# A change to a kernel

A Trainium2 kernel in raw Bass. Each change is traced through the code before it is run; then its result is given, and at the end why.

## The inputs

From the reference program:

~~~python
kernel_name = 'mk_gnn_resnorm_d1_gnn_r8_c74cbb'
_drawn_inputs = setup_inputs
def setup_inputs(seed: int=0):
    np.random.seed(seed)
    _w = jnp.asarray
    def _rec_inputs():
        import jax
        import jax.numpy as jnp
        _gk = jax.random.key(seed)
        x = -0.0003713 + 1 * jax.random.normal(jax.random.fold_in(_gk, 1), (6250, 256), jnp.float32)
        src = jax.random.randint(jax.random.fold_in(_gk, 2), (100000,), 0, 6250, jnp.int32)
        dst = jnp.minimum((6250 * jax.random.uniform(jax.random.fold_in(_gk, 3), (100000,)) ** 2.0).astype(jnp.int32), 49999)
        _o = jnp.argsort(dst, stable=True)
        src = src[_o]
        dst = dst[_o]
        edge_attr_64 = 0.000189758 + 1.00013 * jax.random.normal(jax.random.fold_in(_gk, 12), (100000, 64), jnp.float32)
        return (x, src, dst, edge_attr_64)
    x, src, dst, edge_attr_64 = _rec_inputs()
    def _L0_gnn_setup():
        import jax, jax.numpy as jnp
        import numpy as np
        N_NODES = 6250
        N_EDGES = 100000
        NODE_IN = 256
        EDGE_OUT = 64
        GLOBAL_IN = 128
        NODE_OUT = 256
        HIDDEN = 512
        N_GRAPHS = 64
        key = jax.random.key(seed)
        ks = jax.random.split(key, 8)
        x = jax.random.normal(ks[0], (N_NODES, NODE_IN), dtype=jnp.float32)
        edge_index = jax.random.randint(ks[1], (2, N_EDGES), 0, N_NODES, dtype=jnp.int64)
        edge_attr = jax.random.normal(ks[2], (N_EDGES, EDGE_OUT), dtype=jnp.float32)
        u = jax.random.normal(ks[3], (N_GRAPHS, GLOBAL_IN), dtype=jnp.float32)
        batch = jnp.sort(jax.random.randint(ks[4], (N_NODES,), 0, N_GRAPHS, dtype=jnp.int64))
        in_dim = NODE_IN + EDGE_OUT + GLOBAL_IN
        b1s = 1.0 / np.sqrt(in_dim)
        b2s = 1.0 / np.sqrt(HIDDEN)
        W1 = jax.random.uniform(ks[5], (in_dim, HIDDEN), dtype=jnp.float32, minval=-b1s, maxval=b1s)
        b1 = jnp.zeros((HIDDEN,), dtype=jnp.float32)
        W2 = jax.random.uniform(ks[6], (HIDDEN, NODE_OUT), dtype=jnp.float32, minval=-b2s, maxval=b2s)
        b2 = jnp.zeros((NODE_OUT,), dtype=jnp.float32)
        return {'x': x, 'edge_index': edge_index, 'edge_attr': edge_attr, 'u': u, 'batch': batch, 'W1': W1, 'b1': b1, 'W2': W2, 'b2': b2}
    _L0_gnn_all = _L0_gnn_setup()
    _L0_gnn_in = {k: v for k, v in _L0_gnn_all.items() if k in ('u', 'W1', 'b1', 'W2', 'b2')}
    del _L0_gnn_all
    return {'x': x, 'src': src, 'dst': dst, 'edge_attr_64': edge_attr_64, 'L0_gnn_u': _L0_gnn_in['u'], 'L0_gnn_W1': _L0_gnn_in['W1'], 'L0_gnn_b1': _L0_gnn_in['b1'], 'L0_gnn_W2': _L0_gnn_in['W2'], 'L0_gnn_b2': _L0_gnn_in['b2']}
def setup_inputs(seed=0):
    import zlib
    import numpy as np
    out = dict(_drawn_inputs(seed))
    spreads = {'L0_gnn_b1': (0.0, 0.1), 'L0_gnn_b2': (0.0, 0.1)}
    factors = {}
    for name, (base, spread) in spreads.items():
        noise = np.random.default_rng([zlib.crc32(name.encode()), seed]).standard_normal(out[name].shape)
        drawn = base * np.exp(spread * noise) if base else spread * noise
        out[name] = jnp.asarray(drawn.astype(out[name].dtype))
    for name, factor in factors.items():
        out[name] = (out[name] * factor).astype(out[name].dtype)
    return out
~~~

## The kernel

This version passes the check below. Parts that the changes do not touch are left out, as marked.

~~~python
from contextlib import ExitStack
import concourse.bass as bass
from concourse import mybir
F32 = mybir.dt.float32
F32R = mybir.dt.float32r
BF16 = mybir.dt.bfloat16
I16 = mybir.dt.int16
I32 = mybir.dt.int32
U32 = mybir.dt.uint32
U16 = mybir.dt.uint16
U8 = mybir.dt.uint8
ALU = mybir.AluOpType
ACT = mybir.ActivationFunctionType
AX = mybir.AxisListType
P = 128
NODES, DIM = 6250, 256
EDGES, FEAT = 100000, 64
HID = 512
EPS = 1e-5
NP = 125
COLS = NODES // NP
BUCKETS = COLS // 2
ROW = FEAT + 1
XPART = 112
KX = DIM // P
# ... lines 26 to 36 left out
BATCHES = CHUNKS * CB
# ... lines 38 to 40 left out
SLOTS = GROUP
assert (BT * P + BUCKETS * (GROUP - 1)) // GROUP <= P
MOST_GROUPS = (BT * P + BUCKETS * (GROUP - 1)) // GROUP
# ... lines 44 to 47 left out
LAST_EDGES = [sum(P if t < FULL - (CHUNKS - 1) * CT else PART_ROWS if t == FULL - (CHUNKS - 1) * CT else 0
                  for t in range(s, CT, CB)) for s in range(CB)]
MOST_ROWS = (CHUNKS - 1) * CB * MOST_GROUPS + sum((n + BUCKETS * (GROUP - 1)) // GROUP for n in LAST_EDGES)
SUPERS = (MOST_ROWS + BUCKETS * (P - 1)) // P
SUPER_PAIRS = -(-SUPERS // 2)
ZERO_SUPER = 2 * SUPER_PAIRS
TRASH = (ZERO_SUPER + 2) * P
TRASH_SLOTS = CB
ZTRASH = TRASH + TRASH_SLOTS * P
CLEARS = BUCKETS + 1
SORT_ROWS = ZTRASH + CLEARS * P
SPARE = P - MOST_GROUPS
SPARE_FROM = MOST_GROUPS // 32 * 32
SUPER_COLS = -(-SUPERS // P)
PLACES = SLOTS * MOST_GROUPS
PERM = -(-(BT * PLACES + SPARE) // 4) * 4
# ... lines 64 to 70 stand in the diff
assert 0 < CLEAR_LAST <= CLEAR_BATCHES
FAR = 1.0e6
FAR_ROW = 65000.0
BIN = BUCKETS * CT
TILE_BIN = BUCKETS * CB
BANK_COLS = 512 // ROW
PAIR_BANKS = -(-BUCKETS // BANK_COLS)
BANKS = 2 * PAIR_BANKS
PSUM_BUFS = 3
PAIR_BUFS = 8
HOT_BUFS = 4
BODY = 2 * PAIR_BUFS
UNUSED = 512 - (BUCKETS - (PAIR_BANKS - 1) * BANK_COLS) * ROW
FILLERS = 17
SUP_TURNS = SUPER_PAIRS // PAIR_BUFS
PLACES_AT_ONCE = 4
assert 2 * SUPER_PAIRS - SUP_TURNS * BODY <= PLACES_AT_ONCE
ACT_SLOT = SLOTS - 1
ACT_OF = 4
ACT_TURN = BODY // ACT_OF * (ACT_OF - 1)
def act_slots(k):
    return k // ACT_OF * (ACT_OF - 1) + min(k % ACT_OF, ACT_OF - 1)
TURN = 3
TURNS = CHUNKS // TURN
assert CHUNKS == TURNS * TURN + 2
# ... lines 96 to 102 stand in the diff
X_PIECES = COLS // X_COLS
X_PIECE = X_COLS * DIM
B2_AHEAD = 3
Z_BUFS = 3
assert X_PIECES * X_COLS == COLS and X_COLS % 2 == 0 and X_COLS // 2 >= B2_AHEAD
STEPS = COLS // 2
PAIR = 10
PAIRS = STEPS // PAIR
NW = 2 * NP
def build(nc, x, src, attr, u, w1, b1, w2, b2, out):
    sorted_rows = nc.dram_tensor("sorted_rows", [SORT_ROWS, GROW], BF16, kind="Internal").ap()
    first_d = nc.dram_tensor("first_d", [BATCHES, E1], U8, kind="Internal").ap()
    jump_d = nc.dram_tensor("jump_d", [BATCHES, E1], U16, kind="Internal").ap()
    clear_d = nc.dram_tensor("clear_d", [CLEARS * P], U32, kind="Internal").ap()
    where_d = nc.dram_tensor("where_d", [2, SUPER_COLS * P], I32, kind="Internal").ap()
    src_main = src[0:FULL * P].rearrange("(p t) -> p t", p=P)
# ... lines 119 to 123 left out
    with ctx:
        def sb(name, shape, dt=F32):
            return ctx.enter_context(nc.sbuf_tensor(name, shape, dt))
        def edge_sb(name, shape, dt=F32):
            return edge_ctx.enter_context(nc.sbuf_tensor(name, shape, dt))
        def pb(name, shape, dt=F32):
            return ctx.enter_context(nc.psum_tensor(name, shape, dt))
        def sem(name):
            return ctx.enter_context(nc.semaphore(name))
        where_row = sb("where_row", [1, 2 * SUPER_COLS * P], I32)
        ident = sb("ident", [P, P])
        b2_all = sb("b2_all", [P, DIM])
# ... lines 136 to 145 left out
        weights_z = sb("weights_z", [P, HID + KH * DIM])
        w1e_raw = weights_z[:, KH * DIM:KH * DIM + HID]
        w2_raw = weights_z[:, 0:KH * DIM]
# ... lines 149 to 153 left out
        x_stage = [edge_sb(f"x_stage{a}", [P, DIM]) for a in range(TURN)]
# ... lines 155 to 160 left out
        picked = edge_sb("picked", [P, SOON])
        node_at = edge_sb("node_at", [P, TILES])
        idx = edge_sb("idx", [P, BATCHES], U32)
        zidx = edge_sb("zidx", [P, CLEARS], U32)
# ... lines 165 to 170 left out
        payload = [payload_all[:, s * GROW // 2:(s + 1) * GROW // 2].bitcast(BF16) for s in range(CB)]
        lane_i = edge_sb("lane_i", [P, 1], I32)
        lane = edge_sb("lane", [P, 2])
        trash_i = edge_sb("trash_i", [P, BATCHES], I32)
        trash = edge_sb("trash", [P, BATCHES])
        ztrash_i = edge_sb("ztrash_i", [P, CLEARS], I32)
        ztrash = edge_sb("ztrash", [P, CLEARS])
        super_i = edge_sb("super_i", [P, SUPER_COLS], I32)
        super_f = edge_sb("super_f", [P, SUPER_COLS])
        one_chunk = edge_sb("one_chunk", [P, 2 * CHUNKS - 1], BF16)
        groups_b = edge_sb("groups_b", [P, CB, BUCKETS], BF16)
        first_b = edge_sb("first_b", [P, BUCKETS, CB], BF16)
        first_u = edge_sb("first_u", [P, CB, E1], U8)
        total = edge_sb("total", [P, BUCKETS])
        supers = edge_sb("supers", [P, BUCKETS])
        sscan = [edge_sb(f"sscan{a}", [P, E1]) for a in range(2)]
# ... lines 187 to 192 stand in the diff
        column = edge_sb("column", [P, SUPER_COLS])
        beyond = edge_sb("beyond", [P, SUPER_COLS])
        where = edge_sb("where", [P, 2, SUPER_COLS], I32)
        chosen = edge_sb("chosen", [P, SOON * E1])
        edge_ctx.close()
        def plane(a, h):
            return attr_buf[a][:, h * PLANE_AT:h * PLANE_AT + CT * PITCH[h]].rearrange("p (t f) -> p t f", f=PITCH[h])
        def parts(a, t):
            halves = attr_buf[a][:, :].bitcast(BF16)
            return bass.AP(halves.tensor, 2 * t * FEAT + 1,
                           [list(halves.ap[0]), [2 * (PLANE_AT + 2 * t), 3], [2, PLANE]])
        H_AT = (COLS * KH * NP * 4 - CHUNKS * BIN * 2) // 4
        in_bucket = pre[:, H_AT:COLS * KH * NP].bitcast(BF16)
        def scratch(at, n):
            return perm_all[:, at * TILES:at * TILES + n]
        src_i = scratch(0, TILES).bitcast(I32)
# ... lines 209 to 218 left out
        x_first = early(HID, X_FIRST * DIM)
        first = pre[:, H_AT - BATCHES * E1 // 4:H_AT].bitcast(U8)
        jumps_at = H_AT - BATCHES * E1 // 4 - BATCHES * E1 // 2
        jumps = pre[:, jumps_at:jumps_at + BATCHES * E1 // 2].bitcast(U16)
        assert all((c + X_FIRST + 1) * KH * NP <= jumps_at + (SOON + (c - 1) * LOOK) * E1 // 2 for c in range(1, LOOKS + 1))
        assert (LOOKS + X_FIRST + 1) * KH * NP <= H_AT - BATCHES * E1 // 4
        made_at = EARLY + HID + X_FIRST * DIM
# ... lines 226 to 228 left out
        scan = [making(TILE_BIN + k * CB * E1, CB * E1).rearrange("p (s b) -> p s b", s=CB) for k in range(2)]
        running = making(TILE_BIN + 2 * CB * E1, CB * E1).rearrange("p (s b) -> p s b", s=CB)
        row_of = making(TILE_BIN + 3 * CB * E1, CB * (1 + E1)).rearrange("p (s b) -> p s b", s=CB)
        assert made_at + TILE_BIN + 3 * CB * E1 + CB * (1 + E1) <= jumps_at
        assert MOST_GROUPS < 256 and SORT_ROWS < FAR_ROW < 65536
        xs = sb("xs", [P, COLS * DIM])
        z = [weights_z[:, b * 2 * DIM:(b + 1) * 2 * DIM] for b in range(Z_BUFS)]
        assert Z_BUFS * 2 * DIM == HID + KH * DIM
        w2r = [sb(f"w2_{part}", [P, KH * DIM], F32R) for part in ("high", "low")]
# ... lines 238 to 253 left out
        before_p = bank(1, CB * BUCKETS).rearrange("p (s b) -> p s b", s=CB)
        total_p = bank(2, BUCKETS)
# ... lines 256 to 262 left out
        table_p = [bank(k, min(BANK_COLS, BUCKETS - k // 2 * BANK_COLS) * ROW) for k in range(BANKS)]
        unused_p = bank(BANKS - 1, UNUSED, 512 - UNUSED)
        h_p = [ps[:, 2 * b * 512:(2 * b + 2) * 512] for b in range(2)]
        y_p = [bank(4 + b) for b in range(2)]
        aggt_p = [bank(6 + b, NW) for b in range(2)]
        s_fill = sem("s_fill")
        s_const = sem("s_const")
        s_clear = sem("s_clear")
        s_src = sem("s_src")
        s_node = sem("s_node")
        s_bucket = sem("s_bucket")
        s_count = sem("s_count")
        s_group = sem("s_group")
        s_prefix = sem("s_prefix")
        s_place = sem("s_place")
        s_place_out = sem("s_place_out")
        s_place_in = [sem(f"s_place_in{k}") for k in range(2)]
# ... lines 280 to 285 stand in the diff
        s_where_out = sem("s_where_out")
        s_where_in = sem("s_where_in")
        s_zero_super = sem("s_zero_super")
        s_clear_out = sem("s_clear_out")
        s_clear_in = sem("s_clear_in")
        s_w = sem("s_w")
        s_b1 = sem("s_b1")
        s_b2 = sem("s_b2")
        s_bias_p = sem("s_bias_p")
        s_bias = sem("s_bias")
        s_attr = [sem(f"s_attr{a}") for a in range(TURN)]
        s_rest = sem("s_rest")
        s_low = sem("s_low")
        s_aux = sem("s_aux")
        s_rank_p = sem("s_rank_p")
        s_pos = sem("s_pos")
# ... lines 302 to 305 left out
        s_spare = sem("s_spare")
# ... lines 307 to 346 left out
        CONSTS = 18 + SLOTS
# ... lines 348 to 350 left out
        def _(sp):
# ... lines 352 to 359 left out
            def load_x(a, c):
                for lo, hi in ((0, XPART), (XPART, NP)):
                    sp.dma_start(x_stage[a][lo:hi, :], x_v[lo:hi, bass.ds(c * DIM + X_FIRST * DIM, DIM)]
                                 ).then_inc(s_x[a], 16)
            sp.dma_start(w1x[:, :, :], w1[0:DIM, :].rearrange("(k p) n -> p k n", p=P)).then_inc(s_first_x, 16)
            for lo, hi in ((0, XPART), (XPART, NP)):
                sp.dma_start(x_first[lo:hi, :], x_v[lo:hi, 0:X_FIRST * DIM]).then_inc(s_first_x, 16)
            sp.dma_start(w1u, w1[DIM + FEAT:DIM + FEAT + P, :]).then_inc(s_w, 16)
# ... lines 368 to 372 left out
            sp.dma_start(b2_all[:, :], b2.partition_broadcast(P)).then_inc(s_b2, 16)
            for a in range(TURN):
                load_x(a, a)
            sp.wait_ge(s_clear, 1)
            for k in range(2):
                sp.dma_start(sorted_rows[(ZERO_SUPER + k) * P:(ZERO_SUPER + k + 1) * P, :], zero_rows[:, :]
                             ).then_inc(s_zero_super, 16)
            sp.wait_ge(s_place, 2)
            sp.dma_start(first_d.rearrange("(c s) b -> c (s b)", s=CB),
                         first_u[0:CHUNKS, :, :].rearrange("c s b -> c (s b)")).then_inc(s_place_out, 16)
            sp.wait_ge(s_place, 3)
            sp.dma_start(jump_d.rearrange("(c s) b -> c (s b)", s=CB),
                         jump[0:CHUNKS, :, :].rearrange("c s b -> c (s b)")).then_inc(s_place_out, 16)
            sp.wait_ge(s_place_out, 2 * 16)
            first_row = first_d.rearrange("j b -> (j b)")
            jump_row = jump_d.rearrange("j b -> (j b)")
# ... lines 389 to 395 stand in the diff
            sp.dma_start(idx[MOST_GROUPS:P - 1, SOON:BATCHES],
                         clear_d[0:whole].rearrange("(p j) -> p j", p=SPARE - 1)).then_inc(s_clear_in, 16)
            sp.dma_start(idx[P - 1:P, SOON:SOON + CLEAR_LAST], clear_d[whole:CLEARS * P].unsqueeze(0)
                         ).then_inc(s_clear_in, 16)
            sp.dma_start(idx[P - 1:P, SOON + CLEAR_LAST:BATCHES], trash_i[P - 1:P, SOON + CLEAR_LAST:BATCHES].bitcast(U32)
                         ).then_inc(s_clear_in, 16)
            def turn(m):
                for a in range(TURN):
                    sp.wait_ge(s_sorted, m * (TURN * CB) + (a * CB - (TURN - 1) * CB + PERM_FREE))
                    load_attr(a, m * TURN + a)
                    sp.wait_ge(s_xt_p, m * TURN + (a - TURN + 1 + X_FIRST))
                    load_x(a, m * TURN + a)
            with sp.Fori(1, 3) as m:
                turn(m)
            for half in range(2):
                turn(3 + half)
                sp.dma_start(w1e_raw[half * FEAT:(half + 1) * FEAT, :], w1[DIM:DIM + FEAT, :]).then_inc(s_w2, 16)
            for k in range(KH):
                turn(5 + k)
                sp.dma_start(w2_raw[:, k * DIM:(k + 1) * DIM], w2[k * P:(k + 1) * P, :]).then_inc(s_w2, 16)
# ... lines 416 to 459 left out
            def store_step(g, b):
                sp.wait_ge(s_out, g * 2 + 2)
                for lo, hi in ((0, XPART), (XPART, NP)):
                    sp.dma_start(out_v[lo:hi, bass.ds(g * (2 * DIM), 2 * DIM)],
# ... lines 464 to 469 left out
        def _(pool):
            nc.gpsimd.memset(src_i[:, FULL:TILES], 0).then_inc(s_fill, 1)
            nc.gpsimd.memset(ones[:, :], 1.0).then_inc(s_const, 1)
            nc.gpsimd.memset(tri[:, :], 1.0).then_inc(s_const, 1)
            nc.gpsimd.memset(tri_strict[:, :], 1.0).then_inc(s_const, 1)
            nc.gpsimd.memset(ident[:, :], 0.0).then_inc(s_const, 1)
            pool.wait_ge(s_const, 4)
            nc.gpsimd.affine_select(out=tri[:, :], in_=tri[:, :], compare_op=ALU.is_ge, fill=0.0,
                                    base=0, pattern=[[1, P]], channel_multiplier=-1).then_inc(s_const, 1)
            nc.gpsimd.affine_select(out=tri_strict[:, :], in_=tri_strict[:, :], compare_op=ALU.is_ge, fill=0.0,
                                    base=-1, pattern=[[1, P]], channel_multiplier=-1).then_inc(s_const, 1)
            nc.gpsimd.affine_select(out=ident[:, :], in_=ident[:, :], compare_op=ALU.not_equal, fill=1.0,
                                    base=0, pattern=[[-1, P]], channel_multiplier=1).then_inc(s_const, 1)
            nc.gpsimd.memset(one_chunk[:, :], 0.0).then_inc(s_const, 1)
            pool.wait_ge(s_const, 8)
            nc.gpsimd.affine_select(out=tri[:, :], in_=tri[:, :], compare_op=ALU.not_equal, fill=-float(OWN),
                                    base=0, pattern=[[-1, P]], channel_multiplier=1).then_inc(s_const, 1)
            nc.gpsimd.memset(one_chunk[:, CHUNKS - 1:CHUNKS], 1.0).then_inc(s_const, 1)
            nc.gpsimd.memset(group_size[:, :], 0.0).then_inc(s_const, 1)
            nc.gpsimd.memset(zeros[:, :], 0.0).then_inc(s_const, 1)
            nc.gpsimd.memset(eps_col[:, :], EPS).then_inc(s_const, 1)
            nc.gpsimd.iota(lane_i[:, :], pattern=[[0, 1]], base=0, channel_multiplier=1).then_inc(s_const, 1)
            nc.gpsimd.iota(trash_i[:, :].rearrange("p (a s) -> p a s", s=TRASH_SLOTS),
                           pattern=[[0, BATCHES // TRASH_SLOTS], [P, TRASH_SLOTS]], base=TRASH,
                           channel_multiplier=1).then_inc(s_const, 1)
            nc.gpsimd.iota(ztrash_i[:, :], pattern=[[P, CLEARS]], base=ZTRASH, channel_multiplier=1).then_inc(s_const, 1)
            nc.gpsimd.iota(super_i[:, :], pattern=[[1, SUPER_COLS]], base=0, channel_multiplier=SUPER_COLS).then_inc(s_const, 1)
            for r in range(SLOTS):
                nc.gpsimd.iota(place_of[:, r * MOST_GROUPS:(r + 1) * MOST_GROUPS], pattern=[[GROUP, MOST_GROUPS]], base=r - OWN,
                               channel_multiplier=0).then_inc(s_const, 1)
            nc.gpsimd.iota(node_of[:, :], pattern=[[1, 2 * P]], base=1, channel_multiplier=0).then_inc(s_const, 1)
            nc.gpsimd.memset(zero_rows[:, :], 0.0).then_inc(s_clear, 1)
# ... lines 502 to 507 stand in the diff
                    nc.gpsimd.memset(plane(a, h)[:, :, FEAT:PLANE], 0.0).then_inc(s_clear, 1)
            pool.wait_ge(s_clear, 2 + 3 * TURN)
            for a in range(TURN):
                nc.gpsimd.memset(plane(a, 2)[:, :, FEAT:FEAT + 1], 1.0).then_inc(s_clear, 1)
# ... lines 512 to 526 stand in the diff
                    in_=payload[s][:, :], in_offset=None).then_inc(s_sent[s], 16)
            pool.wait_ge(s_w2, (2 + KH) * 16)
            for high, whole in ((w1er[0], w1e_raw[:, :]), (w2r[0], w2_raw[:, :])):
                nc.gpsimd.tensor_copy(high[:, :], whole).then_inc(s_w_hi, 1)
            nc.gpsimd.memset(w1er[1][:, :].bitcast(F32), 0.0).then_inc(s_w_hi, 1)
            for n, (low, whole, high) in enumerate(((w1er[1][0:FEAT, :], w1e_raw[0:FEAT, :], w1er[0][0:FEAT, :]),
                                                    (w2r[1][:, :], w2_raw[:, :], w2r[0][:, :]))):
                pool.wait_ge(s_w_hi, 3)
                nc.gpsimd.tensor_tensor(low, whole, high.bitcast(F32), ALU.subtract).then_inc(s_w_lo, 1)
            pool.wait_ge(s_b2, 16)
            def add_b2(g):
                if g % (X_COLS // 2) == 0:
                    pool.wait_ge(s_xs[g // (X_COLS // 2)], 2 * 16)
                for c in range(2 * g, 2 * g + 2):
                    column_x = xs[0:NP, c * DIM:(c + 1) * DIM]
                    nc.gpsimd.tensor_tensor(column_x, column_x, b2_all[0:NP, :], ALU.add).then_inc(s_xb, 1)
            for g in range(B2_AHEAD):
                add_b2(g)
            def low_hidden(g, b):
                for c in range(2):
                    at, end = c * KH * NP, (c + 1) * KH * NP
                    pool.wait_ge(s_relu, g * 2 + c + 1)
                    nc.gpsimd.tensor_tensor(h_r[b][1][:, at:end], pre[:, g * KH * NW + at:g * KH * NW + end],
                                            h_r[b][0][:, at:end].bitcast(F32), ALU.subtract).then_inc(s_h_lo, 1)
# ... lines 551 to 556 left out
        def _(act):
# ... lines 558 to 567 left out
            def save_xt(d, a, b=0):
                act.wait_ge(s_xt_p, d + 1)
                nc.scalar.copy(xt[a][:, :, :], xt_p[b].rearrange("p (k n) -> p k n", n=NP)).then_inc(s_xt, 1)
# ... lines 571 to 573 left out
                for k in range(KH):
                    last = nc.scalar.activation(pre[:, bass.ds(d * (KH * NP) + k * NP, NP)], pre_p[b][:, k * NP:(k + 1) * NP],
                                                ACT.Identity, bias=hid_bias[:, k:k + 1])
                last.then_inc(s_pre, 1)
            def chunk(c, a, first=False, ahead=True):
                for s in range(CB):
                    if s == CB - 2:
                        if first:
                            save_xt(c + X_FIRST, a)
                            save_pre(c + X_FIRST)
                        save_xt(c + (1 + X_FIRST), (a + 1) % TURN)
                        if not first:
                            save_pre(c + X_FIRST)
                    evacuate(c, s, first)
                    if s == 1 and ahead:
                        node_column((a + 1) % TURN, c + 1)
# ... lines 590 to 602 stand in the diff
            save_pre(X_FIRST - 1)
            act.wait_ge(s_node, 10)
            act.wait_ge(s_clear, 2 + 4 * TURN)
            node_column(0, 0)
            act.wait_ge(s_spare, 1)
            for a in range(TURN):
                chunk(a, a, first=(a == 0))
            with act.Fori(1, TURNS) as m:
                for a in range(TURN):
                    chunk(m * TURN + a, a)
            chunk(CHUNKS - 2, 0)
            chunk(CHUNKS - 1, 1, ahead=False)
            for n in range(1, X_LAST):
                d = COLS - X_LAST + n
                save_xt(d, d % TURN, n % 2)
                save_pre(d - 1, (n - 1) % 2)
# ... lines 619 to 653 left out
            def normalize(g, b):
                act.wait_ge(s_shift, g + 1)
                whole = z[g % Z_BUFS]
                for c in range(2):
                    nc.scalar.activation(whole[0:NP, c * DIM:(c + 1) * DIM], whole[0:NP, c * DIM:(c + 1) * DIM],
# ... lines 659 to 675 left out
        def _(pe):
            pe.sem_inc(s_sorted, PERM_FREE)
            pe.sem_inc(s_pre, 1)
            def transpose_x(d, x_rows, b=0):
                for k in range(KX):
                    last = nc.tensor.transpose(xt_p[b][:, k * NP:(k + 1) * NP], x_rows[:, k * P:(k + 1) * P],
                                               ident[0:NP, 0:NP])
                last.then_inc(s_xt_p, 1)
            def first_layer_x(d, a, b=0, others=0):
                pe.wait_ge(s_xt, d + 1)
                pe.wait_ge(s_pre, d + (1 - others))
                for k in range(KH):
                    for c in range(KX):
                        last = nc.tensor.matmul(pre_p[b][:, k * NP:(k + 1) * NP], w1x[:, c, k * P:(k + 1) * P],
                                                xt[a][:, c, :], start=(c == 0), stop=(c == KX - 1))
                last.then_inc(s_pre_p, 1)
            def keep_going(n):
# ... lines 693 to 712 stand in the diff
            for c in range(HALF_C):
                count(c)
            pe.wait_ge(s_bucket, 2 + 2 * BUCKETS)
            for c in range(HALF_C, CHUNKS):
                last = count(c)
            last.then_inc(s_count, 1)
            first_layer_x(1, 1)
            transpose_first(2)
            pe.wait_ge(s_group, 4)
            for k in range(CB):
                nc.tensor.matmul(total_p, ones[0:CHUNKS, :], groups_b[0:CHUNKS, k, :], start=(k == 0), stop=(k == CB - 1))
            nc.tensor.matmul(before_p[0:CHUNKS, :, :], tri_strict[0:CHUNKS, 0:CHUNKS], groups_b[0:CHUNKS, :, :],
                             start=True, stop=False)
            for k in range(CB - 1):
                last = nc.tensor.matmul(
                    before_p[0:CHUNKS, k + 1:CB, :], ones[0:CHUNKS, 0:CHUNKS],
                    groups_b[0:CHUNKS, k, :].unsqueeze(1).to_broadcast([CHUNKS, CB - 1 - k, BUCKETS]),
# ... lines 730 to 868 left out
            def second_layer(g, b):
# ... lines 870 to 873 left out
                for part in range(2):
                    for c in range(2):
                        if part == 1:
                            pe.wait_ge(s_h_lo, g * 2 + (c + 1 + 4))
                        for k in range(KH):
                            at = (c * KH + k) * NP
                            for w_part in range(2 - part):
                                last = nc.tensor.matmul(y_p[b][0:NP, c * DIM:(c + 1) * DIM],
                                                        h_r[b][part][:, at:at + NP],
                                                        w2r[w_part][:, k * DIM:(k + 1) * DIM],
# ... lines 884 to 896 left out
        def _(dve):
            nc.vector.memset(bucket, 99.0).then_inc(s_node, 1)
            nc.vector.memset(scan[0][:, :, 0:1], 0.0).then_inc(s_supers, 1)
            nc.vector.memset(sscan[0][:, 0:1], 0.0).then_inc(s_supers, 1)
            nc.vector.memset(running[:, :, 0:1], 0.0).then_inc(s_supers, 1)
            nc.vector.memset(running[:, :, 1:E1], 1.0).then_inc(s_supers, 1)
            nc.vector.memset(first_b[:, :, :], 0.0).then_inc(s_supers, 1)
            nc.vector.memset(row_of[:, :, 0:1], 0.0).then_inc(s_supers, 1)
            nc.vector.memset(row_of[:, :, E1:1 + E1], FAR_ROW).then_inc(s_supers, 1)
# ... lines 906 to 908 left out
            nc.vector.tensor_scalar(work, src_f, 1.0 / COLS, -0.5 + 0.5 / COLS, ALU.mult, ALU.add).then_inc(s_node, 1)
            dve.wait_ge(s_node, 3)
            nc.vector.tensor_scalar(node_p, work, MAGIC, MAGIC, ALU.add, ALU.subtract).then_inc(s_node, 1)
            dve.wait_ge(s_node, 4)
            nc.vector.scalar_tensor_tensor(node_c, node_p, -float(COLS), src_f, ALU.mult, ALU.add).then_inc(s_node, 1)
            dve.wait_ge(s_node, 5)
            nc.vector.tensor_scalar(work, node_c, 0.5, -0.25, ALU.mult, ALU.add).then_inc(s_node, 1)
            dve.wait_ge(s_node, 6)
            nc.vector.tensor_scalar(src_f, work, MAGIC, MAGIC, ALU.add, ALU.subtract).then_inc(s_node, 1)
# ... lines 918 to 921 left out
            hots = in_bucket.rearrange("p (n b s) -> p n b s", b=BUCKETS, s=CB)
            for h in range(0, CHUNKS, HALF_C):
                for b in range(BUCKETS):
                    nc.vector.tensor_scalar(hots[:, h * BT:(h + HALF_C) * BT, b, :],
                                            bucket.rearrange("p (n s) -> p n s", s=CB)[:, h * BT:(h + HALF_C) * BT, :],
                                            float(b), None, ALU.is_equal).then_inc(s_bucket, 1)
            nc.vector.scalar_tensor_tensor(work, src_f, -2.0, node_c, ALU.mult, ALU.add).then_inc(s_node, 1)
            dve.wait_ge(s_node, 8)
            nc.vector.scalar_tensor_tensor(work, work, float(P), node_p, ALU.mult, ALU.add).then_inc(s_node, 1)
            dve.wait_ge(s_node, 9)
            nc.vector.tensor_scalar(node_at[:, :], work, 1.0, None, ALU.add).then_inc(s_node, 1)
# ... lines 933 to 935 left out
            def rest(h, a, loaded):
# ... lines 937 to 939 left out
                nc.vector.tensor_tensor(left, whole, high, ALU.subtract).then_inc(s_rest, 1)
            def low_part(c, h, a):
# ... lines 942 to 944 left out
                nc.vector.tensor_tensor(low, left, middle, ALU.subtract).then_inc(s_low, 1)
            def place(c):
                dve.wait_ge(s_rank_p, c + 1)
                nc.vector.tensor_reduce(pos[:, bass.ds(c * CT, CT)].rearrange("p (t s) -> p t s", s=CB), rank_p.rearrange("p (t b s) -> p t s b", b=BUCKETS, s=CB),
# ... lines 949 to 953 left out
            nc.vector.tensor_reduce(groups[0:CHUNKS, :, :],
                                    count_p[0:CHUNKS, :].rearrange("c (t b s) -> c s b t", s=CB, t=BT),
                                    AX.X, ALU.add).then_inc(s_group, 1)
            dve.wait_ge(s_group, 1)
            nc.vector.tensor_scalar(groups[0:CHUNKS, :, :], groups[0:CHUNKS, :, :], 1.0 / GROUP, 0.5 - 0.5 / GROUP,
                                    ALU.mult, ALU.add).then_inc(s_group, 1)
            dve.wait_ge(s_group, 2)
            nc.vector.tensor_scalar(groups[0:CHUNKS, :, :], groups[0:CHUNKS, :, :], MAGIC, MAGIC,
                                    ALU.add, ALU.subtract).then_inc(s_group, 1)
            dve.wait_ge(s_group, 3)
            nc.vector.tensor_copy(groups_b[0:CHUNKS, :, :], groups[0:CHUNKS, :, :]).then_inc(s_group, 1)
            dve.wait_ge(s_supers, 7)
            nc.vector.tensor_copy(scan[0][0:CHUNKS, :, 1:E1], groups[0:CHUNKS, :, :]).then_inc(s_group, 1)
            dve.wait_ge(s_group, 5)
            flat = [v[0:CHUNKS, :, :].rearrange("c s b -> c (s b)") for v in (running, scan[0], scan[1])]
            nc.vector.tensor_tensor_scan(flat[2], flat[0], flat[1], 0.0, ALU.mult, ALU.add).then_inc(s_group, 1)
            begin = scan[1]
            dve.wait_ge(s_group, 6)
            nc.vector.tensor_copy(first_b[0:CHUNKS, :, :].rearrange("c b s -> c s b"), begin[0:CHUNKS, :, 0:BUCKETS]
                                  ).then_inc(s_place, 1)
            nc.vector.tensor_copy(first_u[0:CHUNKS, :, :], begin[0:CHUNKS, :, :]).then_inc(s_place, 1)
            dve.wait_ge(s_prefix, 1)
            nc.vector.tensor_scalar(supers[:, :], total_p, 1.0 / P, 0.5 - 0.5 / P, ALU.mult, ALU.add).then_inc(s_supers, 1)
            nc.vector.tensor_copy(total[:, :], total_p).then_inc(s_supers, 1)
            dve.wait_ge(s_supers, 9)
            nc.vector.tensor_scalar(sscan[0][:, 1:E1], supers[:, :], MAGIC, MAGIC,
                                    ALU.add, ALU.subtract).then_inc(s_supers, 1)
            dve.wait_ge(s_supers, 10)
            nc.vector.tensor_tensor_scan(sscan[1][:, :], running[:, 0, :], sscan[0][:, :], 0.0, ALU.mult, ALU.add
                                         ).then_inc(s_supers, 1)
            super_of = sscan[1]
            dve.wait_ge(s_supers, 11)
            rows = row_of[0:CHUNKS, :, 1:E1]
            nc.vector.scalar_tensor_tensor(rows, super_of[0:CHUNKS, 0:BUCKETS].unsqueeze(1).to_broadcast([CHUNKS, CB, BUCKETS]),
                                           float(P), begin[0:CHUNKS, :, 0:BUCKETS], ALU.mult, ALU.subtract).then_inc(s_supers, 1)
            dve.wait_ge(s_supers, 12)
            nc.vector.tensor_tensor(rows, rows, before_p[0:CHUNKS, :, :], ALU.add).then_inc(s_supers, 1)
# ... lines 991 to 1003 stand in the diff
                n = (hi - lo) * E1
                nc.vector.scalar_tensor_tensor(chosen[:, 0:n], first[:, lo * E1:hi * E1], lane[:, 0:1],
                                               jumps[:, lo * E1:hi * E1], ALU.is_le, ALU.mult).then_inc(s_pick, 1)
                dve.wait_ge(s_pick, 6 + 2 * k)
                nc.vector.tensor_reduce(picked[:, 0:hi - lo], chosen[:, 0:n].rearrange("p (j b) -> p j b", b=E1),
                                        AX.X, ALU.add).then_inc(s_pick, 1)
                dve.wait_ge(s_pick, 7 + 2 * k)
                rows = P if k == 0 else MOST_GROUPS
                nc.vector.scalar_tensor_tensor(idx[0:rows, lo:hi], picked[0:rows, 0:hi - lo], lane[0:rows, 0:1],
                                               trash[0:rows, lo:hi], ALU.add, ALU.min).then_inc(s_idx, 1)
            nc.vector.memset(perm_ends, 0.0).then_inc(s_spare_places, 1)
            place(0)
            def find_places(c, s):
                dve.wait_ge(s_pos, c + 1)
                dve.wait_ge(s_sorted, c * CB + (s + 1))
                for t in range(BT):
# ... lines 1020 to 1022 left out
            def chunk(c, a, loaded, look=None):
                ahead = (a + 1) % TURN
                find_places(c, 0)
                if loaded is not None:
                    rest(0, ahead, loaded)
                find_places(c, 1)
                if c == 0:
                    low_part(0, 1, 0)
                if loaded is not None:
                    low_part(c + 1, 0, ahead)
                find_places(c, 2)
                if loaded is not None:
                    rest(1, ahead, loaded)
                find_places(c, 3)
                if loaded is not None:
                    low_part(c + 1, 1, ahead)
                find_places(c, 4)
# ... lines 1040 to 1064 stand in the diff
                nc.vector.tensor_tensor(passed[:, :, :],
                                        super_of[:, 1:E1].unsqueeze(1).to_broadcast([P, SUPER_COLS, BUCKETS]),
                                        super_f[:, :].unsqueeze(2).to_broadcast([P, SUPER_COLS, BUCKETS]), ALU.is_le
# ... lines 1068 to 1089 stand in the diff
                if c == WHERE_CHUNK:
                    find_supers()
                chunk(c, c % TURN, ((c + 1) // TURN + 1) * 16, look(c) if c <= LOOKS else None)
            chunk(CHUNKS - 2, (CHUNKS - 2) % TURN, 16 * (TURNS + 2))
            chunk(CHUNKS - 1, (CHUNKS - 1) % TURN, None)
            def super_turn(m, count=BODY):
                for k in range(count):
                    if k % 2 == 0:
                        dve.wait_ge(s_sup[k // 2], m * 16 + 16)
                    dve.wait_ge(s_added, m * BODY + (k + 1 + SUP_FREE - HOT_BUFS))
                    for r in range(SLOTS if k % ACT_OF == ACT_OF - 1 else ACT_SLOT):
                        last = nc.vector.tensor_scalar(onehot[k % HOT_BUFS][:, r, :], node_of[:, :], place_in[k][:, r, :],
                                                       None, ALU.is_equal)
                    last.then_inc(s_hot[k % HOT_BUFS], 1)
            with dve.Fori(0, SUP_TURNS) as m:
                super_turn(m)
# ... lines 1106 to 1111 left out
            def table_bank(k):
                lo = k // 2 * BANK_COLS
                hi = min(lo + BANK_COLS, BUCKETS)
# ... lines 1115 to 1125 left out
            def mean(k):
                lo, hi, sums = table_bank(k)
                nc.vector.tensor_tensor(mean_of[:, k % 2, lo:hi, :], sums[:, :, 0:FEAT],
                                        counts[:, k % 2, lo:hi].unsqueeze(2).to_broadcast([P, hi - lo, FEAT]),
                                        ALU.mult).then_inc(s_agg, 1)
            def hidden_sum(g, b):
                dve.wait_ge(s_h_p, g + 3)
                both = pre[:, bass.ds(g * (2 * KH * NP), 2 * KH * NP)].rearrange("p (c k n) -> p k c n", c=2, n=NP)
                for r in range(2):
                    nc.vector.tensor_tensor(
                        both[:, 2 * r:2 * r + 2, :, :],
                        h_p[b][:, r * 512:r * 512 + 2 * NW].rearrange("p (k c n) -> p k c n", k=2, c=2),
                        both[:, 2 * r:2 * r + 2, :, :], ALU.add).then_inc(s_hsum, 1)
            def split_means(q):
# ... lines 1140 to 1146 left out
                nc.vector.tensor_tensor(low, whole, high.bitcast(F32), ALU.subtract).then_inc(s_mean_lo, 1)
            def moments(g, b):
# ... lines 1149 to 1152 left out
                for c in range(2):
                    nc.vector.tensor_tensor(whole[0:NP, c * DIM:(c + 1) * DIM], y_p[b][0:NP, c * DIM:(c + 1) * DIM],
                                            xs[0:NP, bass.ds(g * (2 * DIM) + c * DIM, DIM)],
                                            ALU.add).then_inc(s_z, 1)
                dve.wait_ge(s_z, g * 2 + (2 + 4))
                for c in range(2):
                    nc.vector.bn_stats(stats[0:NP, b, c, :], whole[0:NP, c * DIM:(c + 1) * DIM]).then_inc(s_stats, 1)
# ... lines 1160 to 1163 left out
            def finish_norm(g, b):
# ... lines 1165 to 1167 left out
                nc.vector.scalar_tensor_tensor(shift[0:NP, b, :], mv[0:NP, b, :, 0], -1.0, rstd[0:NP, b, :],
                                               ALU.mult, ALU.mult).then_inc(s_shift, 1)
# ... lines 1170 to 1190 left out
def kernel(**inputs):
# ... lines 1192 to 1201 left out
    out = nc.dram_tensor("out_0", (NODES, DIM), F32, kind="ExternalOutput").ap()
# ... lines 1203 to 1205 left out
~~~

## The check

Each version is built for the chip and then run in the instruction-level simulator with its race detector on. The run must end, and the outputs must be finite and agree with the reference within bounds. A version can fail by a data race, a semaphore race, a deadlock, NaN or inf, wrong values, a read of memory that it has not written, or a refusal by the build. The simulator fills memory that was never written with NaN and refuses most reads of bytes that still belong to an earlier tile.

## Change 1, to the kernel above

~~~diff
--- before.py
+++ after.py
@@ -64,7 +64,7 @@
 OWN = 1024
 assert MOST_GROUPS * GROUP < OWN
 E1 = BUCKETS + 1
-SOON = 24
+SOON = 12
 MAGIC = 12582912.0
 CLEAR_BATCHES = BATCHES - SOON
 CLEAR_LAST = CLEARS * P - (SPARE - 1) * CLEAR_BATCHES
@@ -96,7 +96,7 @@
 X_FIRST = 3
 WHERE_CHUNK = 30
 X_LAST = COLS - CHUNKS - X_FIRST
-LOOK = 11
+LOOK = 12
 LOOKS = -(-(BATCHES - SOON) // LOOK)
 assert LOOKS + 3 <= CHUNKS and LOOK <= SOON and X_FIRST % TURN == 0
 X_COLS = 10
@@ -187,6 +187,7 @@
         jump = edge_sb("jump", [P, CB, E1], U16)
         zrow = edge_sb("zrow", [P, CLEARS])
         zlimit = edge_sb("zlimit", [P, BUCKETS])
+        zbeyond = edge_sb("zbeyond", [P, BUCKETS])
         passed = edge_sb("passed", [P, SUPER_COLS, BUCKETS])
         bucket_at = edge_sb("bucket_at", [P, SUPER_COLS])
         bank_at = edge_sb("bank_at", [P, SUPER_COLS])
@@ -280,6 +281,8 @@
         s_first_x = sem("s_first_x")
         s_pick = sem("s_pick")
         s_idx = sem("s_idx")
+        s_zrow = sem("s_zrow")
+        s_zidx = sem("s_zidx")
         s_supers = sem("s_supers")
         s_lookup = sem("s_lookup")
         s_where = sem("s_where")
@@ -389,7 +392,7 @@
             for k, (lo, hi) in enumerate(((0, SOON * E1), (SOON * E1, BATCHES * E1))):
                 sp.dma_start(first[:, lo:hi], first_row[lo:hi].partition_broadcast(P)).then_inc(s_place_in[k], 16)
                 sp.dma_start(jumps[:, lo:hi], jump_row[lo:hi].partition_broadcast(P)).then_inc(s_place_in[k], 16)
-            sp.wait_ge(s_idx, 3)
+            sp.wait_ge(s_zidx, 1)
             sp.dma_start(clear_d.rearrange("(p b) -> p b", p=P), zidx[:, :]).then_inc(s_clear_out, 16)
             sp.wait_ge(s_clear_out, 16)
             whole = (SPARE - 1) * CLEAR_BATCHES
@@ -502,6 +505,11 @@
             pool.wait_ge(s_const, CONSTS)
             nc.gpsimd.affine_select(out=group_size[:, :], in_=group_size[:, :], compare_op=ALU.not_equal, fill=float(GROUP),
                                     base=0, pattern=[[-1, P]], channel_multiplier=1).then_inc(s_clear, 1)
+            nc.gpsimd.tensor_copy(lane[:, 0:1], lane_i[:, :]).then_inc(s_pick, 1)
+            nc.gpsimd.tensor_scalar(lane[:, 1:2], lane_i[:, :], float(-P), None, ALU.add).then_inc(s_pick, 1)
+            nc.gpsimd.tensor_copy(trash[:, :], trash_i[:, :]).then_inc(s_pick, 1)
+            nc.gpsimd.tensor_copy(ztrash[:, :], ztrash_i[:, :]).then_inc(s_pick, 1)
+            nc.gpsimd.tensor_copy(super_f[:, :], super_i[:, :]).then_inc(s_pick, 1)
             for a in range(TURN):
                 nc.gpsimd.memset(attr_buf[a][:, CT * FEAT:CT * FEAT + 2], 0.0).then_inc(s_clear, 1)
                 for h in range(1, 3):
@@ -512,15 +520,37 @@
             pool.wait_ge(s_bucket, 2 + 2 * BUCKETS)
             pool.wait_ge(s_clear, 2 + 4 * TURN)
             nc.gpsimd.memset(payload_all[SPARE_FROM:P, :], 0.0).then_inc(s_spare, 1)
+            super_of = sscan[1]
+            pool.wait_ge(s_pick, 5)
+            pool.wait_ge(s_spare, 1)
+            pool.wait_ge(s_supers, 11)
+            nc.gpsimd.tensor_scalar(zrow[:, 0:BUCKETS], super_of[:, 1:E1], float(P), lane[:, 1:2], ALU.mult, ALU.add
+                                    ).then_inc(s_zrow, 1)
+            nc.gpsimd.tensor_scalar(zrow[:, BUCKETS:CLEARS], super_of[:, BUCKETS:E1], float(P), lane[:, 0:1],
+                                    ALU.mult, ALU.add).then_inc(s_zrow, 1)
+            nc.gpsimd.tensor_scalar(zlimit[:, :], super_of[:, 0:BUCKETS], float(P), None, ALU.mult).then_inc(s_zrow, 1)
+            pool.wait_ge(s_zrow, 3)
+            nc.gpsimd.tensor_tensor(zlimit[:, :], zlimit[:, :], total[:, :], ALU.add).then_inc(s_zrow, 1)
+            pool.wait_ge(s_zrow, 4)
+            nc.gpsimd.tensor_tensor(zlimit[:, :], zlimit[:, :], zrow[:, 0:BUCKETS], ALU.subtract).then_inc(s_zrow, 1)
+            nc.gpsimd.tensor_tensor(zbeyond[:, :], ztrash[:, 0:BUCKETS], zrow[:, 0:BUCKETS], ALU.subtract).then_inc(s_zrow, 1)
+            pool.wait_ge(s_zrow, 6)
+            nc.gpsimd.tensor_scalar(zlimit[:, :], zlimit[:, :], 0.0, None, ALU.is_gt).then_inc(s_zrow, 1)
+            pool.wait_ge(s_zrow, 7)
+            nc.gpsimd.tensor_tensor(zbeyond[:, :], zbeyond[:, :], zlimit[:, :], ALU.mult).then_inc(s_zrow, 1)
+            pool.wait_ge(s_zrow, 8)
+            nc.gpsimd.tensor_tensor(zrow[:, 0:BUCKETS], zrow[:, 0:BUCKETS], zbeyond[:, :], ALU.add).then_inc(s_zrow, 1)
+            pool.wait_ge(s_zrow, 9)
+            nc.gpsimd.tensor_copy(zidx[:, :], zrow[:, :]).then_inc(s_zidx, 1)
             for n in range(BATCHES):
                 s = n % CB
                 if n == 0:
                     pool.wait_ge(s_idx, 1)
                 if n == SOON:
                     pool.wait_ge(s_clear_in, 3 * 16)
-                    pool.wait_ge(s_idx, 4)
+                    pool.wait_ge(s_idx, 2)
                 if n > SOON and (n - SOON) % LOOK == 0:
-                    pool.wait_ge(s_idx, 4 + (n - SOON) // LOOK)
+                    pool.wait_ge(s_idx, 2 + (n - SOON) // LOOK)
                 pool.wait_ge(s_pay, n + 1 + PSUM_FREE)
                 pool.indirect_dma_start(
                     out=sorted_rows, out_offset=bass.IndirectOffsetOnAxis(ap=idx[:, n:n + 1], axis=0),
@@ -590,13 +620,13 @@
             act.sem_inc(s_pre_p, 1)
             act.wait_ge(s_const, 1)
             nc.scalar.activation(shift[:, 0, 0:1], ones[:, 0:1], ACT.Identity, bias=1.0)
+            save_xt(0, 0)
             act.wait_ge(s_bias_p, 1)
             act.wait_ge(s_b1, 16)
             for k in range(KH):
                 nc.scalar.activation(hid_bias[:, k:k + 1], bias_p[:, k:k + 1], ACT.Identity, bias=b1_col[:, k:k + 1]
                                      ).then_inc(s_bias, 1)
             act.wait_ge(s_bias, KH)
-            save_xt(0, 0)
             for d in range(1, X_FIRST):
                 save_xt(d, d)
                 save_pre(d - 1)
@@ -693,20 +723,20 @@
                 for k in range(n):
                     nc.tensor.matmul(bank(3), ones[:, :], ones[:, 0:1].to_broadcast([P, 512]), start=True, stop=True)
             pe.wait_ge(s_const, 1)
-            keep_going(32)
+            keep_going(24)
+            def transpose_first(d):
+                transpose_x(d, x_first[0:NP, d * DIM:(d + 1) * DIM])
             pe.wait_ge(s_const, CONSTS)
             pe.wait_ge(s_first_x, 3 * 16)
+            transpose_first(0)
             pe.wait_ge(s_w, 2 * 16)
             for k in range(KH):
                 last = nc.tensor.matmul(bias_p[:, k:k + 1], w1u[:, k * P:(k + 1) * P], u_col[:, :],
                                         start=True, stop=True)
             last.then_inc(s_bias_p, 1)
-            def transpose_first(d):
-                transpose_x(d, x_first[0:NP, d * DIM:(d + 1) * DIM])
             def count(c):
                 return nc.tensor.matmul(count_p[0:CHUNKS, :], one_chunk[:, CHUNKS - 1 - c:2 * CHUNKS - 1 - c],
                                         in_bucket[:, c * BIN:(c + 1) * BIN], start=(c == 0), stop=(c == CHUNKS - 1))
-            transpose_first(0)
             first_layer_x(0, 0)
             transpose_first(1)
             pe.wait_ge(s_bucket, 2 + BUCKETS)
@@ -991,13 +1021,6 @@
             dve.wait_ge(s_supers, 13)
             nc.vector.tensor_tensor(jump[0:CHUNKS, :, :], row_of[0:CHUNKS, :, 1:1 + E1], row_of[0:CHUNKS, :, 0:E1],
                                     ALU.subtract).then_inc(s_place, 1)
-            def constants():
-                dve.wait_ge(s_const, CONSTS)
-                nc.vector.tensor_copy(lane[:, 0:1], lane_i[:, :]).then_inc(s_pick, 1)
-                nc.vector.tensor_scalar(lane[:, 1:2], lane_i[:, :], float(-P), None, ALU.add).then_inc(s_pick, 1)
-                nc.vector.tensor_copy(trash[:, :], trash_i[:, :]).then_inc(s_pick, 1)
-                nc.vector.tensor_copy(ztrash[:, :], ztrash_i[:, :]).then_inc(s_pick, 1)
-                nc.vector.tensor_copy(super_f[:, :], super_i[:, :]).then_inc(s_pick, 1)
             def find_rows(k, lo, hi):
                 dve.wait_ge(s_place_in[min(k, 1)], 2 * 16)
                 dve.wait_ge(s_pick, 5 + 2 * k)
@@ -1040,25 +1063,9 @@
                 find_places(c, 5)
                 if loaded is not None:
                     place(c + 1)
-                if c == 0:
-                    constants()
                 if look is not None:
                     find_rows(*look)
             chunk(0, 0, 16, (0, 0, SOON))
-            nc.vector.tensor_scalar(zrow[:, 0:BUCKETS], super_of[:, 1:E1], float(P), lane[:, 1:2], ALU.mult, ALU.add
-                                    ).then_inc(s_lookup, 1)
-            nc.vector.tensor_scalar(zrow[:, BUCKETS:CLEARS], super_of[:, BUCKETS:E1], float(P), lane[:, 0:1],
-                                    ALU.mult, ALU.add).then_inc(s_idx, 1)
-            nc.vector.scalar_tensor_tensor(zlimit[:, :], super_of[:, 0:BUCKETS], float(P), total[:, :], ALU.mult, ALU.add
-                                           ).then_inc(s_lookup, 1)
-            dve.wait_ge(s_lookup, 2)
-            nc.vector.tensor_tensor(zlimit[:, :], zrow[:, 0:BUCKETS], zlimit[:, :], ALU.is_lt).then_inc(s_lookup, 1)
-            dve.wait_ge(s_lookup, 3)
-            nc.vector.scalar_tensor_tensor(zrow[:, 0:BUCKETS], zlimit[:, :], FAR, zrow[:, 0:BUCKETS], ALU.mult, ALU.add
-                                           ).then_inc(s_lookup, 1)
-            dve.wait_ge(s_lookup, 4)
-            dve.wait_ge(s_idx, 2)
-            nc.vector.tensor_tensor(zidx[:, :], zrow[:, :], ztrash[:, :], ALU.min).then_inc(s_idx, 1)
             def look(c):
                 return c, SOON + (c - 1) * LOOK, min(SOON + c * LOOK, BATCHES)
             def find_supers():
@@ -1068,22 +1075,22 @@
                                         ).then_inc(s_lookup, 1)
                 nc.vector.tensor_scalar(beyond[:, :], super_f[:, :], 2.0, super_of[:, BUCKETS:E1], ALU.mult, ALU.is_ge
                                         ).then_inc(s_lookup, 1)
-                dve.wait_ge(s_lookup, 6)
+                dve.wait_ge(s_lookup, 2)
                 nc.vector.tensor_reduce(bucket_at[:, :], passed[:, :, :], AX.X, ALU.add).then_inc(s_lookup, 1)
                 nc.vector.scalar_tensor_tensor(beyond[:, :], beyond[:, :], FAR, super_f[:, :], ALU.mult, ALU.add
                                                ).then_inc(s_lookup, 1)
-                dve.wait_ge(s_lookup, 8)
+                dve.wait_ge(s_lookup, 4)
                 nc.vector.tensor_scalar(where[:, 1, :], beyond[:, :], float(ZERO_SUPER // 2), float(2 * P), ALU.min,
                                         ALU.mult).then_inc(s_where, 1)
                 nc.vector.tensor_scalar(column[:, :], bucket_at[:, :], float(BUCKETS - 1), None, ALU.min).then_inc(s_lookup, 1)
-                dve.wait_ge(s_lookup, 9)
+                dve.wait_ge(s_lookup, 5)
                 nc.vector.tensor_scalar(bank_at[:, :], column[:, :], 1.0 / BANK_COLS, -0.5 + 0.5 / BANK_COLS, ALU.mult,
                                         ALU.add).then_inc(s_lookup, 1)
-                dve.wait_ge(s_lookup, 10)
+                dve.wait_ge(s_lookup, 6)
                 nc.vector.tensor_scalar(bank_at[:, :], bank_at[:, :], MAGIC, MAGIC, ALU.add, ALU.subtract
                                         ).then_inc(s_lookup, 1)
                 nc.vector.tensor_scalar(column[:, :], column[:, :], float(ROW), None, ALU.mult).then_inc(s_lookup, 1)
-                dve.wait_ge(s_lookup, 12)
+                dve.wait_ge(s_lookup, 8)
                 nc.vector.scalar_tensor_tensor(where[:, 0, :], bank_at[:, :], float(1024 - BANK_COLS * ROW), column[:, :],
                                                ALU.mult, ALU.add).then_inc(s_where, 1)
             for c in range(1, CHUNKS - 2):
~~~

### Trace

1. The diff in order.
 - `SOON` 24→12 and `LOOK` 11→12: these resize `picked`, `chosen`, `CLEAR_BATCHES`, `CLEAR_LAST` and `LOOKS`.
 - New SBUF tensor `zbeyond`; new semaphores `s_zrow`, `s_zidx`.
 - SP waits `s_zidx` instead of `s_idx` 3.
 - Five constant conversions move from DVE to Pool, on `s_pick`.
 - The `zrow`/`zlimit`/`zidx` arithmetic moves to Pool; Pool's `s_idx` waits fall by two.
 - ACT's `save_xt(0, 0)` moves ahead of the bias reads.
 - PE's `transpose_first(0)` moves ahead of the bias matmuls; 24 fillers replace 32.
 - DVE loses `constants()` and the zero-row block; `s_lookup` values fall by four.

2. Constants. `find_places` 0 to 5 gives CB=6. A printed DVE read of `count_p` uses `(t b s)`, and the numbers fit BT=3, CT=18, BIN=450, CHUNKS=44 (14·3+2), BATCHES=264. GROUP=4 gives MOST_GROUPS=459//4=114 and SPARE=14; GROUP=5 would make CLEAR_LAST negative. CLEAR_BATCHES becomes 252, CLEAR_LAST = 3328−13·252 = 52, inside 1..252. LOOKS=252/12=21, 24≤44, and LOOK 12≤SOON 12. These asserts hold.

3. Overlay asserts. KH·NP=500, H_AT=15100, `jumps_at`=15100−1716−3432=9952. The condition is 500(c+4) ≤ 9952+156c. At c=1 it is 2500≤10108; at c=11, 7500≤11668; at c=21, 12500≤13228. The last assert is 12500≤13384. All hold.
 Could ACT overwrite `jumps` before the lookup reads it? `save_pre(c+4)` runs in ACT's chunk c+1 after evacuating batch 3 of that chunk, which needs DVE places issued after `find_rows(c)`; inside it `dve.wait_ge(s_pick, 6 + 2 * k)` proves the jumps read finished. The assert covers the pre-columns written up to then.

4. Lookup counts. `find_rows(0)` makes `s_idx` 1 and `find_rows(k)` makes it k+1. Pool waits 1 at n=0, 2 at n=12, 3 at n=24, and 22 at n=252; the final value is 1+21=22. Lookup c covers batches 12c to 12c+11, chunks 2c and 2c+1, and ends DVE chunk c, so c=1 serves batch 12 at the start of chunk 2. No cycle follows. `chosen` holds 312 elements and every look uses at most 12·26=312; `picked` takes 12.

5. Clears. SP fills `idx[114:127, 12:264]` with 13·252=3276 entries, then 52 entries in lane 127, then 200 trash entries. All 3328 are covered. Earlier the `s_idx` 3 wait put this after `find_rows(0)`; that order is gone. Do the writes meet? `find_rows(0)` writes columns 0:12, the later looks write partitions 0:114, and SP writes partitions 114 and up in columns 12 and up. They are disjoint. Pool's `s_clear_in` wait at n=12 precedes the first read.

6. Pool constants. Pool has waited `CONSTS` (18+4=22 increments, all its own), so `lane_i`, `trash_i`, `ztrash_i` and `super_i` are complete. Five `s_pick` increments follow. DVE's `find_rows(0)` waits 5, and DVE itself increments only past that wait, so neither engine's wait for 5 can be met by DVE counts. The first DVE read of `lane` and `trash` lies behind it. The removed `dve.wait_ge(s_const, CONSTS)` also covered later reads such as `node_of` in `super_turn`. Is that order lost? Pool passed the same wait before incrementing `s_pick`, so DVE inherits it through `s_pick` 5. `find_supers` reads `super_f` at chunk 30, after the same wait.

7. Pool zero rows. `s_supers` runs 7 at start, then 8 and 9 (`supers`, `total`), 10, and 11 (`sscan[1]`), so the wait for 11 covers both sources on all 128 partitions. The steps count: three writes, wait 3; add, wait 4; two subtracts, wait 6; `is_gt`, wait 7; product, wait 8; sum, wait 9; `zidx`. The Trainium skill's GPSIMD page warns that consecutive Pool instructions are no barrier between cores; here every dependent step waits, and each partition stays on its own core.
 Values: old code sent a row to `ztrash` when zrow<limit, else kept it. New code adds (ztrash−zrow)·[limit−zrow>0], the same choice, exact because every magnitude is far below 2^24. An empty bucket has zrow ≤ limit−1, so even a negative zrow becomes trash. Column 25 loses its `min`, but its rows are at most SUPERS·P+127, below `ZTRASH`, so the min never acted.

8. Operand legality. All new Pool operands are SBUF, none PSUM; the per-partition scalars are fp32 `[P, 1]`; `scalar_tensor_tensor` is replaced by simple tensor/scalar operations. The Trainium skill does not list which comparison ALU operations GpSimd refuses; nothing printed points to a refusal of `is_gt`.

9. Deadlock around Pool's new wait. To reach `s_supers` 11 DVE needs `s_prefix` from PE, which needs `s_group` 4 and the early x layers. Printed lines there need Pool only for constants and fills issued earlier. SP has already issued the place-in DMAs before waiting for `s_zidx`. Pool needs nothing from SP's later lines until n=12. The chain is acyclic.

10. `s_lookup`. passed, beyond: 2; reduce and `beyond`: 4; column: 5; bank: 6; bank and column: 8. Each wait matches.

11. Early PE/ACT order. PE: transpose 0, `s_w`, bias, then `first_layer_x(0, 0)` waiting `s_xt` 1 and `s_pre` 1. ACT: `save_xt(0, 0)`, then bias. No cycle, and `hid_bias` is complete before `save_pre(0)`. Transpose 1 reuses `xt_p[0]` only after `s_xt` 1.
 Does a PSUM bank now collide? Formerly `s_xt` 1 came after the reads of `bias_p`; now `pre_p[0]`, `xt_p[0]` and `count_p` writes can overlap them. `xt_p[0]` was already written beside those reads, so its bank differs. The banks of `bias_p`, `pre_p` and `count_p` are in lines left out; a shared bank would be a conflict, and the printed lines show none.

12. Space. `zbeyond` adds 100 bytes per partition, `chosen` drops 1248 and `picked` 48, so edge space shrinks. `xs` and the tensors allocated after it reuse the edge space; Pool's new reads end before `s_zidx`, which SP awaits before its later work.

13. Weighing. All counts, asserts and values close. The riskiest new access is PE writing `pre_p[0]` while ACT may read `bias_p`; no printed line closes it and none shows a shared bank. The riskiest moved data, `lane` and `trash`, is closed by `dve.wait_ge(s_pick, 5 + 2 * k)`. The forecast is a pass, with a bank conflict as the leading alternative.

Verdict before the run: it passes the check (chance of passing: 74 in 100).

### Result

The version passed the check. It also gave the right result on a Trainium2 chip.

## Why change 1 passed

A near version failed with a data race:

~~~text
RaceCondition: Serialization hazard (Pool instruction with Q7 core 0 writing SBUF partitions 96-111 then Pool instruction with Q7 core 6 writing SBUF partitions 96-111): the earlier instruction is Pool instruction #48 and engine Pool is only synchronized with Pool instructions through #47 when the current instruction issues; two Q7 cores both reading, or both writing, the same 16 SBUF partitions at the same time can corrupt data and hang the Pool engine (seen on trn2 hardware). Make the Pool engine wait for the earlier instruction's completion before it issues the current one.
Earlier instruction:
[cut]
~~~

From that version to this one:

~~~diff
--- before.py
+++ after.py
@@ -523,4 +523,5 @@
             super_of = sscan[1]
             pool.wait_ge(s_pick, 5)
+            pool.wait_ge(s_spare, 1)
             pool.wait_ge(s_supers, 11)
             nc.gpsimd.tensor_scalar(zrow[:, 0:BUCKETS], super_of[:, 1:E1], float(P), lane[:, 1:2], ALU.mult, ALU.add
~~~

The weak spot is the seam where the moved arithmetic meets the instruction issued just before it on Pool. `SPARE_FROM = MOST_GROUPS // 32 * 32` is 114 // 32 * 32 = 96, so `nc.gpsimd.memset(payload_all[SPARE_FROM:P, :], 0.0)` starts at partition 96. In a Pool compute instruction the Q7 cores are counted from the operand's start, so core 0 writes 96-111 there. The next Pool compute instruction writes `zrow[:, 0:BUCKETS]` from partition 0, so core 6 writes 96-111.

`pool.wait_ge(s_spare, 1)` keeps this right: the memset increments `s_spare`, so it has completed before the first `zrow` write issues. The near version differs only by lacking that line. Its message names exactly core 0, then core 6, on 96-111, with Pool synchronized only through #47 and the earlier instruction #48; #48 is the memset, since the one added line waits only for the memset's semaphore and the fault is gone. `s_pick`, `s_supers` and `s_clear` do not wait for it.

The deciding rule comes from the message: two cores must not read, or write, the same 16 partitions at once, even in unrelated tensors.

In the kernel before the change, indirect DMAs followed the memset. Pool's later compute likely came behind `s_pay`, fed by ACT after `act.wait_ge(s_spare, 1)`; the `s_pay` increments are in lines left out.

The trace in hindsight. No step reached the deciding point: the added `pool.wait_ge(s_spare, 1)` is never mentioned, and the pass was forecast without closing that risk. Step 7 says "each partition stays on its own core". That holds inside the new block, whose operands start at partition 0, but is false at its seam: the memset before it starts at 96, so partitions 96-111 go from core 0 to core 6. The other numbers recount correctly, including CLEAR_LAST 52 and 22 for `s_idx`.

Step 11 left the banks of `bias_p`, `pre_p` and `count_p` open, and step 8 left `is_gt` on GpSimd open. The build, the simulator run and the right result on a chip settle `is_gt`; for the banks, the checker found no conflict in its run. Step 12's reuse by `xs` leans partly on left-out lines.

To carry over. When compute is moved onto Pool, compare the start partition of each new operand with those of the earlier Pool instructions not yet known complete; where they differ, as 96 and 0 here, look for a wait or an explicit drain that covers the earlier instruction, even if the tensors are unrelated.
